# A change to a kernel

A Trainium2 kernel in Tile for eight cores. Each change is traced through the code before it is run; then its result is given, and at the end why.

## The inputs

From the reference program:

~~~python
kernel_name = 'mk_conv_seq_d1_conv_nchw512_aa349c'
_drawn_inputs = setup_float32
def setup_float32(seed: int = 0):
    np.random.seed(seed)
    _w = jnp.asarray
    def _rec_inputs():
        import jax
        import jax.numpy as jnp
        _gk = jax.random.key(0)
        x = -0.000125 + 0.9999 * jax.random.normal(jax.random.fold_in(_gk, 1), (4, 512, 128, 128), jnp.float32)
        return x
    x = _rec_inputs()
    def _L0_conv_setup():
        import jax, jax.numpy as jnp
        import numpy as np
        DIM = 512
        NB = 8
        BS = DIM // NB
        MODES = (64, 33)
        LAM = 0.01
        B, H, W = (4, 128, 128)
        def _complex_linear(zr, zi, wr, wi, br, bi):
            yr = jnp.einsum('bhwni,nij->bhwnj', zr, wr) - jnp.einsum('bhwni,nij->bhwnj', zi, wi) + br
            yi = jnp.einsum('bhwni,nij->bhwnj', zr, wi) + jnp.einsum('bhwni,nij->bhwnj', zi, wr) + bi
            return (yr, yi)
        def _softshrink(y, lam):
            return jnp.sign(y) * jnp.maximum(jnp.abs(y) - lam, 0.0)
        key = jax.random.key(0)
        ks = jax.random.split(key, 10)
        f32 = jnp.float32
        return {'x': jax.random.normal(ks[0], (B, DIM, H, W), dtype=f32), 'w1_real': jax.random.normal(ks[1], (NB, BS, BS), dtype=f32) * 0.02, 'w1_imag': jax.random.normal(ks[2], (NB, BS, BS), dtype=f32) * 0.02, 'b1_real': jax.random.normal(ks[3], (NB, BS), dtype=f32) * 0.02, 'b1_imag': jax.random.normal(ks[4], (NB, BS), dtype=f32) * 0.02, 'w2_real': jax.random.normal(ks[5], (NB, BS, BS), dtype=f32) * 0.02, 'w2_imag': jax.random.normal(ks[6], (NB, BS, BS), dtype=f32) * 0.02, 'b2_real': jax.random.normal(ks[7], (NB, BS), dtype=f32) * 0.02, 'b2_imag': jax.random.normal(ks[8], (NB, BS), dtype=f32) * 0.02, 'fuse_w': jax.random.normal(ks[9], (DIM, DIM), dtype=f32) * 0.02}
    _L0_conv_all = _L0_conv_setup()
    _L0_conv_in = {k: v for k, v in _L0_conv_all.items() if k in ('w1_real', 'w1_imag', 'b1_real', 'b1_imag', 'w2_real', 'w2_imag', 'b2_real', 'b2_imag', 'fuse_w', )}
    del _L0_conv_all
    return {
        "x": x,
        "L0_conv_w1_real": _L0_conv_in["w1_real"],
        "L0_conv_w1_imag": _L0_conv_in["w1_imag"],
        "L0_conv_b1_real": _L0_conv_in["b1_real"],
        "L0_conv_b1_imag": _L0_conv_in["b1_imag"],
        "L0_conv_w2_real": _L0_conv_in["w2_real"],
        "L0_conv_w2_imag": _L0_conv_in["w2_imag"],
        "L0_conv_b2_real": _L0_conv_in["b2_real"],
        "L0_conv_b2_imag": _L0_conv_in["b2_imag"],
        "L0_conv_fuse_w": _L0_conv_in["fuse_w"],
    }
def setup_float32(seed=0):
    import zlib
    import numpy as np
    out = dict(_drawn_inputs(seed))
    spreads = {}
    factors = {'L0_conv_w1_real': 8.0,
     'L0_conv_w1_imag': 8.0,
     'L0_conv_b1_real': 8.0,
     'L0_conv_b1_imag': 8.0,
     'L0_conv_w2_real': 8.0,
     'L0_conv_w2_imag': 8.0,
     'L0_conv_b2_real': 8.0,
     'L0_conv_b2_imag': 8.0}
    for name, (base, spread) in spreads.items():
        noise = np.random.default_rng([zlib.crc32(name.encode()), seed]).standard_normal(out[name].shape)
        drawn = base * np.exp(spread * noise) if base else spread * noise
        out[name] = jnp.asarray(drawn.astype(out[name].dtype))
    for name, factor in factors.items():
        out[name] = (out[name] * factor).astype(out[name].dtype)
    return out
def setup_inputs():
    return {k: jnp.asarray(v).astype(jnp.bfloat16) for k, v in setup_float32(0).items()}
~~~

## The kernel

This version passes the check below.

~~~python
from contextlib import ExitStack
import numpy as np
import ml_dtypes
from concourse import bass, mybir
from concourse.libnrt import PhysicalAddress, get_dma_mask_from_physical, logical_to_physical_core_id
ET = mybir.EngineType
ACT = mybir.ActivationFunctionType
ALU = mybir.AluOpType
BF = mybir.dt.bfloat16
F32 = mybir.dt.float32
GROUP = [list(range(8))]
LAM = 0.01
KW, KH = 33, 64
KWP = 5
def input_shard_spec():
    blk = (("core_a", "core_b", "hbm"), None, None)
    bias = (("core_a", "core_b", "hbm"), None)
    return {
        "L0_conv_w1_real": blk, "L0_conv_w1_imag": blk, "L0_conv_w2_real": blk, "L0_conv_w2_imag": blk,
        "L0_conv_b1_real": bias, "L0_conv_b1_imag": bias, "L0_conv_b2_real": bias, "L0_conv_b2_imag": bias,
    }
def _tables():
    n = np.arange(128)
    s = 1.0 / np.sqrt(128.0)
    th = 2 * np.pi * np.outer(n, np.arange(KH)) / 128
    tw = 2 * np.pi * np.outer(n, np.arange(KW)) / 128
    fh = np.concatenate([np.cos(th), -np.sin(th)], 1) * s
    fh2 = np.concatenate([np.concatenate([fh[p::2], fh[p::2]], 0) for p in (0, 1)], 1)
    fw = np.concatenate([np.cos(tw), np.sin(tw)], 1) * s
    ident = np.eye(128)
    c, i = np.cos(th).T * s, np.sin(th).T * s
    gri = np.concatenate([np.concatenate([c, -i], 0), np.concatenate([i, c], 0)], 1)
    gir = np.concatenate([np.concatenate([-i, c], 0), np.concatenate([c, i], 0)], 1)
    iw = np.zeros((128, 128))
    for kw in range(KW):
        a = (1.0 if kw == 0 else 2.0) * s
        iw[10 + 2 * kw] = a * np.cos(tw[:, kw])
        iw[11 + 2 * kw] = -a * np.sin(tw[:, kw])
    return np.concatenate([fh2, fw, ident, gri, gir, iw], 1).astype(ml_dtypes.bfloat16)
def _phys(arm, rank):
    return logical_to_physical_core_id(arm.logical - arm.logical % 8 + rank, arm.node_id_4)
def kernel(tc, ins, outs):
    nc = tc.nc
    out = outs[0]
    x = ins["x"]
    tab_d = nc.inline_tensor(_tables(), name="tab")
    zero_d = nc.inline_tensor(np.zeros((10, 8192), ml_dtypes.bfloat16), name="zero")
    with ExitStack() as es:
        pool = lambda name, bufs, **k: es.enter_context(tc.tile_pool(name=name, bufs=bufs, **k))
        const = pool("const", 1)
        p_t1 = pool("t1", 1)
        p_ck = pool("ck", 2)
        p_ex = pool("ex", 1)
        p_mine = pool("mine", 7)
        ps_a = pool("psa", 5, space=bass.MemoryType.PSUM)
        ps_o = pool("pso", 3, space=bass.MemoryType.PSUM)
        tab = const.tile([128, tab_d.shape[1]], BF, name="tabs")
        fh, cw, sw, ident = tab[:, 0:256], tab[:, 256:289], tab[:, 289:322], tab[:, 322:450]
        gri, gir, iw = tab[:, 450:706], tab[:, 706:962], tab[0:80, 962:1090]
        xa = const.tile([128, 32, 2, 128], BF, name="xa")
        xs_t = [const.tile([128, 4, 2048], BF, name=f"xs{i}") for i in range(2)]
        tok = const.tile([128, 32], BF, name="tok")
        ntok = [0]
        stage = const.tile([128, 2048], BF, name="stage")
        NS = 6
        slots_t = [const.tile([128, 7, 512], BF, name=f"slots{i}") for i in range(NS)]
        dr_t = [const.tile([128, 8, KWP * KH], BF, name=f"dr{i}") for i in range(2)]
        gd_t = [const.tile([80, 16, 512], BF, name=f"gd{i}") for i in range(2)]
        def load_xa(b, n, g0, g1, buf=xa):
            w = 32 // n
            for arm in tc.SwitchCoreId([ET.SP], n=128):
                for g in range(g0, g1):
                    for half in range(2):
                        c0 = 64 * (arm.logical % 8) + 32 * half + w * g
                        nc.sync.dma_start(
                            out=buf[64 * half:64 * half + 64, w * g:w * g + w, :, :].rearrange("p c r w -> p c (r w)"),
                            in_=x[b, c0:c0 + w, :, :].rearrange("c (p r) w -> p c (r w)", r=2))
        def load_xs(b):
            for arm in tc.SwitchCoreId([ET.SP], n=128):
                h0 = 16 * (arm.logical % 8)
                for ct in range(0, 4, 2):
                    nc.sync.dma_start(
                        out=xs_t[b % 2][:, ct:ct + 2, :],
                        in_=x[b, 128 * ct:128 * ct + 256, h0:h0 + 16, :].rearrange("(t c) h w -> c t (h w)", t=2))
        def mark():
            t = ntok[0]
            ntok[0] += 1
            nc.vector.memset(tok[:, t:t + 1], 0.0)
            return t
        def piece(kind, b, p):
            buf = xa if kind == "xa" else xs_t[b % 2]
            for arm in tc.SwitchCoreId([ET.Pool], n=128):
                rank = arm.logical % 8
                if rank == 0:
                    continue
                if kind == "xa":
                    for half in range(2):
                        c0 = rank * 64 + 32 * half + 8 * p
                        nc.gpsimd.dma_start(
                            out=buf[64 * half:64 * half + 64, 8 * p:8 * p + 8, :, :].rearrange("p c r w -> p c (r w)"),
                            in_=x[b, c0:c0 + 8, :, :].rearrange("c (p r) w -> p c (r w)", r=2))
                else:
                    nc.gpsimd.dma_start(
                        out=buf[:, p, :], in_=x[b, 128 * p:128 * p + 128, 16 * rank:16 * rank + 16, :].rearrange("c h w -> c (h w)"))
        feeds = []
        def feed_credit(kind, b, n=1):
            f = len(feeds)
            t = mark()
            feeds.append((kind, b, n))
            buf = xa if kind == "xa" else xs_t[b % 2]
            first = 1
            for arm in tc.SwitchCoreId([ET.Pool], n=128):
                if arm.logical % 8 == 0:
                    masks = [get_dma_mask_from_physical(int(arm) % 128, _phys(arm, k)) for k in range(first, first + 4)]
                    total = sum(bin(m).count("1") for m in masks)
                    for i, m in enumerate(masks):
                        pa = PhysicalAddress.from_phys(_phys(arm, first + i), node_id=arm.node_id_4)
                        cc.remote_sem_update(s_fcredit[f], pid=pa.pnc, routing_id=pa.rid, release=[tok[:, t:t + 1]] if i == 0 else [],
                                             dma_engine_mask=m, local_sem=l_fcredit)
                    cc.wait_inc(l_fcredit, total, block_collective=True)
                    total = sum(bin(get_dma_mask_from_physical(p, int(arm) % 128)).count("1") for p in [_phys(arm, k) for k in range(first, first + 4)])
                    cc.wait_inc(s_feed[f], n * total, acquire=[buf[:]])
                q = arm.logical % 8 - first
                if not 0 <= q < 4:
                    continue
                if kind == "xa":
                    for half in range(2):
                        c0 = 32 * half + 8 * q
                        nc.gpsimd.dma_start(
                            out=stage[64 * half:64 * half + 64, :].rearrange("p (c f) -> p c f", c=8),
                            in_=x[b, c0:c0 + 8, :, :].rearrange("c (p r) w -> p c (r w)", r=2))
                else:
                    nc.gpsimd.dma_start(out=stage[:], in_=x[b, 128 * q:128 * q + 128, 0:16, :].rearrange("c h w -> c (h w)"))
        def feed(part=0):
            f = len(feeds) - 1
            kind, b, n = feeds[f]
            buf = xa if kind == "xa" else xs_t[b % 2]
            first = 1
            for arm in tc.SwitchCoreId([ET.Pool], n=128):
                rank = arm.logical % 8
                here, root = int(arm) % 128, _phys(arm, 0)
                q = rank - first
                mine = 0 <= q < 4
                if mine:
                    mask = get_dma_mask_from_physical(here, root)
                    back = get_dma_mask_from_physical(root, here)
                    if part == 0:
                        cc.wait_inc(s_fcredit[f], bin(back).count("1"), block_collective=True)
                    pa = PhysicalAddress.from_phys(root, node_id=arm.node_id_4)
                    if kind == "xa":
                        cs = slice(8 // n * part, 8 // n * (part + 1))
                        src = stage[:].rearrange("p (c r w) -> p c r w", c=8, r=2)[:, cs, :, :]
                        dst = buf[:, 8 * q + cs.start:8 * q + cs.stop, :, :]
                    else:
                        cs = slice(2048 // n * part, 2048 // n * (part + 1))
                        src, dst = stage[:, cs], buf[:, q, cs]
                    cc.remote_dma(dst, src, remote_sem=s_feed[f], pid=pa.pnc, routing_id=pa.rid, dma_engine_mask=mask, local_sem=l_feed[f])
        def feed_settle():
            f = len(feeds) - 1
            first = 1
            for arm in tc.SwitchCoreId([ET.Pool], n=128):
                if 0 <= arm.logical % 8 - first < 4:
                    mask = get_dma_mask_from_physical(int(arm) % 128, _phys(arm, 0))
                    cc.wait_inc(l_feed[f], feeds[f][2] * bin(mask).count("1"), acquire_for_writing=[stage[:]], block_collective=True)
        flip = [0]
        def evict(o, i):
            flip[0] ^= 1
            if flip[0]:
                nc.scalar.copy(out=o, in_=i)
            else:
                nc.vector.tensor_copy(o, i)
        es.enter_context(tc.manual_schedule(engines={ET.PE, ET.Activation, ET.DVE, ET.SP, ET.Pool}))
        cc = es.enter_context(tc.collective(
            replica_groups=GROUP, shared_outs=[t[:] for t in slots_t + dr_t + gd_t + xs_t + [xa, tok]], sems=8 * NS + 34))
        left = list(cc.sems)
        take = lambda n: [left.pop(0) for _ in range(n)]
        s_data = [take(7) for _ in range(NS)]
        s_credit, s_x1, s_x2 = take(NS), take(4), take(8)
        l_data, l_x, s_feed, s_fcredit = take(6), take(2), take(4), take(4)
        l_credit, l_fcredit = take(1)[0], take(1)[0]
        l_feed = take(4)
        BL = nc.gpsimd.remote_dma_broadcast_local_sem_inc
        open_x, open_g = [], []
        def settle_g():
            while open_g:
                src = open_g.pop()
                if src is None:
                    continue
                for arm in tc.SwitchCoreId([ET.Pool], n=128):
                    if arm.logical % 8:
                        cc.wait_inc(l_x[1], BL * src[1], acquire_for_writing=[src[0][:]], block_collective=True)
        def settle_x():
            while open_x:
                sem, src = open_x.pop()
                cc.wait_inc(sem, BL, acquire_for_writing=[src], block_collective=True)
        warm = const.tile([128, 1], F32, name="warm")
        nc.vector.memset(warm[:], 0.0)
        nc.scalar.activation(warm[:], warm[:], ACT.Gelu)
        nc.sync.dma_start(out=tab[:, 0:256], in_=tab_d[:, 0:256])
        gs0 = p_ex.tile([128, KWP * 2, 512], BF, name="gs")
        early = gs0[:, 0:8, :].rearrange("p a (c r w) -> p (a c) r w", c=2, r=2)
        load_xa(0, 4, 0, 2, early)
        load_xa(0, 4, 2, 4)
        nc.sync.dma_start(out=tab[:, 256:1090], in_=tab_d[:, 256:1090])
        fwt = [stage[:, 1024 * t:1024 * t + 1024].rearrange("p (t c) -> p t c", t=2) for t in range(2)]
        for t in range(2):
            nc.sync.dma_start(out=fwt[t], in_=ins["L0_conv_fuse_w"][256 * t:256 * t + 256, :].rearrange("(t p) c -> p t c", p=128))
        w1 = const.tile([128, 128], BF, name="w1")
        w2 = const.tile([128, 128], BF, name="w2")
        bb = const.tile([128, 2], BF, name="bb")
        for col, r, i in ((0, "L0_conv_b1_real", "L0_conv_b1_imag"), (1, "L0_conv_b2_real", "L0_conv_b2_imag")):
            nc.gpsimd.dma_start(out=bb[0:64, col:col + 1], in_=ins[r][0, :].unsqueeze(1))
            nc.gpsimd.dma_start(out=bb[64:128, col:col + 1], in_=ins[i][0, :].unsqueeze(1))
        for q, w, r, i in ((nc.gpsimd, w1, "L0_conv_w1_real", "L0_conv_w1_imag"), (nc.sync, w2, "L0_conv_w2_real", "L0_conv_w2_imag")):
            q.dma_start(out=w[0:64, 0:64], in_=ins[r][0, :, :])
            q.dma_start(out=w[64:128, 64:128], in_=ins[r][0, :, :])
            q.dma_start(out=w[0:64, 64:128], in_=ins[i][0, :, :])
            q.dma_start(out=w[64:128, 0:64], in_=ins[i][0, :, :])
        load_xs(0)
        dd = const.tile([128, 8 * KWP, KH], BF, name="dd")
        nc.vector.memset(dd[:, 0:KWP, :], 0.0)
        nc.vector.memset(dd[:, KWP + KW:, :], 0.0)
        b1 = const.tile([128, 1], F32, name="b1")
        b2p = const.tile([128, 1], F32, name="b2p")
        b2m = const.tile([128, 1], F32, name="b2m")
        nid = const.tile([128, 128], BF, name="nid")
        wt = const.tile([128, 4, 512], BF, name="wt")
        wn = const.tile([128, 2, 4, 512], BF, name="wn")
        def prep_small():
            for w in (w1, w2):
                nc.vector.tensor_scalar(out=w[64:128, 0:64], in0=w[64:128, 0:64], scalar1=-1.0, scalar2=None, op0=ALU.mult)
            nc.vector.tensor_copy(b1[:], bb[:, 0:1])
            nc.vector.tensor_scalar(out=nid[:], in0=ident, scalar1=-1.0, scalar2=None, op0=ALU.mult)
            nc.vector.tensor_scalar(out=b2p[:], in0=bb[:, 1:2], scalar1=-1.0, scalar2=LAM, op0=ALU.mult, op1=ALU.add)
            nc.vector.tensor_scalar(out=b2m[:], in0=bb[:, 1:2], scalar1=-1.0, scalar2=-LAM, op0=ALU.mult, op1=ALU.add)
        def prep(ct):
            sl = slice(128 * ct, 128 * ct + 128)
            ps = ps_o.tile([128, 512], F32, name="po")
            for ot in range(4):
                o = slice(128 * ot, 128 * ot + 128)
                nc.tensor.matmul(ps[:, o], lhsT=fwt[ot // 2][:, ot % 2, sl], rhs=ident, start=True, stop=True)
            nc.vector.tensor_copy(wn[:, 0, ct, :], ps[:])
        def prep_plus():
            nc.scalar.copy(out=wt[:], in_=wn[:, 0, :, :])
            for ct in range(4):
                sl = slice(128 * ct, 128 * ct + 128)
                nc.vector.tensor_tensor(out=wt[:, ct, sl], in0=wt[:, ct, sl], in1=ident, op=ALU.add)
        def prep_swap():
            nc.sync.dma_start(out=wn[64:128, 1, :, :], in_=wn[0:64, 0, :, :])
            nc.sync.dma_start(out=wn[0:64, 1, :, :], in_=wn[64:128, 0, :, :])
        def s1(b):
            t1 = p_t1.tile([128, KH, 3, 64], BF, name="t1")
            def neg(q):
                if b == 0:
                    nc.scalar.mul(out=t1[:, :, 2, 8 * q:8 * q + 8], in_=t1[:, :, 0, 8 * q:8 * q + 8], mul=-1.0)
                else:
                    nc.vector.tensor_scalar(out=t1[:, :, 2, 8 * q:8 * q + 8], in0=t1[:, :, 0, 8 * q:8 * q + 8], scalar1=-1.0, scalar2=None, op0=ALU.mult)
                nc.vector.tensor_scalar(out=t1[:, :, 2, 32 + 8 * q:40 + 8 * q], in0=t1[:, :, 0, 32 + 8 * q:40 + 8 * q], scalar1=-1.0, scalar2=None, op0=ALU.mult)
            def step(g):
                pa = [ps_a.tile([128, 4, 2, KH], F32, name="ps") for _ in range(2)]
                for j in range(4):
                    for r in range(2):
                        for half in range(2):
                            p = slice(64 * half, 64 * half + 64)
                            nc.tensor.matmul(pa[half][:, j, :, :], lhsT=(early if b == 0 and g < 4 else xa)[p, 4 * g + j, r, :], rhs=fh[p, 128 * r:128 * r + 128], start=r == 0, stop=r == 1)
                for half in range(2):
                    c = slice(32 * half + 4 * g, 32 * half + 4 * g + 4)
                    evict(t1[:, :, 0:2, c].rearrange("w k r c -> w r k c"), pa[half][:].rearrange("w c r k -> w r k c"))
                if g % 2:
                    neg(g // 2)
            return t1, [lambda g=g: step(g) for g in range(8)]
        def s2_mlp(b, t1):
            zs, hs = {}, {}
            def s2(g):
                ps = ps_a.tile([128, 8, KW], F32, name="ps")
                z = p_ck.tile([128, 8, KW], BF, name="z", bufs=4)
                for j in range(8):
                    kh = 8 * g + j
                    nc.tensor.matmul(ps[:, j, :], lhsT=t1[:, kh, 0:2, :], rhs=cw, start=True, stop=False)
                    nc.tensor.matmul(ps[:, j, :], lhsT=t1[:, kh, 1:3, :], rhs=sw, start=False, stop=True)
                nc.scalar.copy(out=z[:], in_=ps[:])
                zs[g] = z
            def l1(g):
                ps = ps_a.tile([128, 8, KW], F32, name="ps")
                h = p_ck.tile([128, 8, KW], BF, name="h", bufs=2)
                nc.tensor.matmul(ps[:], lhsT=w1[:], rhs=zs[g][:], start=True, stop=True)
                nc.scalar.activation(h[:], ps[:], ACT.Gelu, bias=b1[:], scale=1.0)
                hs[g] = h
            late = []
            def finish():
                for g, d, t, z in late:
                    o = dd[:, KWP:KWP + KW, 8 * g:8 * g + 8].rearrange("c w h -> c h w")
                    nc.vector.tensor_tensor(out=t[:] if z else o, in0=d[:], in1=t[:], op=ALU.subtract)
                    if z:
                        nc.vector.tensor_tensor(out=o, in0=t[:], in1=z[:], op=ALU.subtract)
                late.clear()
            def l2(g):
                h, z = hs.pop(g), zs.pop(g)
                y = ps_a.tile([128, 8, KW], F32, name="ps")
                t = p_ck.tile([128, 8, KW], F32, name="t", bufs=3)
                nc.tensor.matmul(y[:], lhsT=w2[:], rhs=h[:], start=True, stop=True)
                d = y
                if b == 0:
                    d = ps_o.tile([128, 8, KW], F32, name="po")
                    nc.tensor.matmul(d[:], lhsT=w2[:], rhs=h[:], start=True, stop=False)
                    nc.tensor.matmul(d[:], lhsT=nid[:], rhs=z[:], start=False, stop=True)
                    z = None
                if b == 0 and g == 7:
                    finish()
                nc.vector.tensor_scalar(out=t[:], in0=y[:], scalar1=b2m[:], scalar2=b2p[:], op0=ALU.max, op1=ALU.min)
                if b == 0 and g < 7:
                    finish()
                late.append((g, d, t, z))
                if b or g == 7:
                    finish()
            def step(i):
                if i < 8:
                    s2(i)
                if 0 <= i - 1 < 8:
                    l1(i - 1)
                if 0 <= i - 2 < 8:
                    l2(i - 2)
            return [lambda i=i: step(i) for i in range(10)]
        def exchange1(b):
            dr = dr_t[b % 2]
            settle_x()
            inc = cc.remote_dma_broadcast_einops(
                dr[:], dd[:].rearrange("p (s k) h -> p s (k h)", s=8), remote_sem=s_x1[b], rearrange="R p S f -> S p R f", local_sem=l_x[0])
            open_x.append((l_x[0], dd[:]))
            cc.wait_inc(s_x1[b], inc, acquire=[dr[:]])
        def fuse(b, parts=1, sends=1):
            W = 512 // parts
            V = W // sends
            gs = []
            st = {}
            lo, hi = slice(0, 64), slice(64, 128)
            def move(o, px, py, c):
                nc.scalar.copy(out=o[lo, c], in_=px[lo, c])
                nc.vector.tensor_copy(o[hi, c], py[hi, c])
            def fstep(part, k):
                dr = dr_t[b % 2]
                if not gs:
                    gs.append(p_ex.tile([128, KWP * 2, 512], BF, name="gs"))
                two = k + 1 < KWP
                px, py = [ps_a.tile([128, W], F32, name="ps") for _ in range(2)]
                s0 = slice(k * KH, k * KH + KH)
                s1_ = slice((k + 1) * KH, (k + 2) * KH) if two else s0
                c0, c1 = (slice(0, W), slice(0, W)) if two else (slice(0, W // 2), slice(W // 2, W))
                for R in range(8):
                    f = dict(start=R == 0, stop=R == 7)
                    w = lambda p, t, c: wn[p, t, R // 2, W * part + c.start:W * part + c.stop]
                    nc.tensor.matmul(px[lo, c0], lhsT=dr[lo, R, s0], rhs=w(lo, R % 2, c0), **f)
                    nc.tensor.matmul(py[hi, c0], lhsT=dr[hi, R, s0], rhs=w(hi, 1 - R % 2, c0), **f)
                    nc.tensor.matmul(px[hi, c1], lhsT=dr[lo, R, s1_], rhs=w(lo, R % 2, c1), **f)
                    nc.tensor.matmul(py[lo, c1], lhsT=dr[hi, R, s1_], rhs=w(hi, 1 - R % 2, c1), **f)
                f0 = p_ck.tile([128, W], BF, name="f0")
                move(f0, px, py, c0)
                if two:
                    f1 = p_ck.tile([128, W], BF, name="f1")
                    move(f1, py, px, c1)
                    st[part, k], st[part, k + 1] = [(f0, gri, c0)], [(f1, gir, c1)]
                else:
                    move(f0, py, px, c1)
                    st[part, k] = [(f0, gri, c0), (f0, gir, c1)]
            def gstep(part, k):
                todo = st.pop((part, k))
                for ri in range(2):
                    ps = ps_a.tile([128, W], F32, name="ps")
                    for f, tb, c in todo:
                        nc.tensor.matmul(ps[:, c], lhsT=tb[:, 128 * ri:128 * ri + 128], rhs=f[:, c], start=True, stop=True)
                    evict(gs[0][:, 2 * k + ri, W * part:W * part + W], ps[:])
            def send(part, v):
                o = slice(W * part + V * v, W * part + V * v + V)
                gd = gd_t[b % 2]
                if part == 0 and v == 0:
                    settle_x()
                sem = s_x2.pop(0)
                for arm in tc.SwitchCoreId([ET.Pool], n=128):
                    if arm.logical % 8:
                        cc.remote_dma_broadcast_einops(
                            gd[:, :, o], gs[0][:, :, o], remote_sem=sem, rearrange="R (S a) j o -> S (R j) a o", local_sem=l_x[1])
                cc.wait_inc(sem, 14, acquire=[gd[:, :, o]])
                open_g.append((gs[0], parts * sends) if part == parts - 1 and v == sends - 1 else None)
            F = lambda p, k: (lambda: fstep(p, k))
            G = lambda p, *ks: (lambda: [gstep(p, k) for k in ks])
            return [f for p in range(parts) for f in
                    [F(p, 0), F(p, 2), G(p, 0, 1), F(p, 4), G(p, 2, 3), G(p, 4)] + [lambda p=p, v=v: send(p, v) for v in range(sends)]]
        def emit(b):
            st = {}
            def dense(i):
                ot, ch = i // 4, i % 4
                o = slice(128 * ot, 128 * ot + 128)
                ps = ps_o.tile([128, 512], F32, name="po")
                for ct in range(4):
                    nc.tensor.matmul(ps[:], lhsT=wt[:, ct, o], rhs=xs_t[b % 2][:, ct, 512 * ch:512 * ch + 512], start=ct == 0, stop=False)
                st[i] = ps
            def fin(i):
                ot, ch = i // 4, i % 4
                o = slice(128 * ot, 128 * ot + 128)
                gd = gd_t[b % 2]
                mine = p_mine.tile([128, 512], BF, name="mine")
                ps = st.pop(i)
                for r in range(4):
                    nc.tensor.matmul(ps[:, 128 * r:128 * r + 128], lhsT=gd[:, 4 * ch + r, o], rhs=iw, start=False, stop=r == 3)
                evict(mine[:], ps[:])
                gather(b, ot, ch, mine)
            def step(i):
                if i + 1 < 16 and i + 1 not in st:
                    dense(i + 1)
                fin(i)
            return [lambda: dense(0), lambda: dense(1)] + [lambda i=i: step(i) for i in range(16)]
        turn = [0]
        LAG = 4
        mines = []
        def gather(b, ot, ch, mine):
            n = turn[0]
            turn[0] += 1
            mines.append(mine)
            slots, data, credit = slots_t[n % NS], s_data[n % NS], s_credit[n % NS]
            for arm in tc.SwitchCoreId([ET.Pool, ET.SP], n=128):
                rank = arm.logical % 8
                here, root = int(arm) % 128, _phys(arm, 0)
                if rank == 0:
                    masks = [get_dma_mask_from_physical(here, _phys(arm, k)) for k in range(1, 8)]
                    if n >= NS:
                        if n > NS:
                            cc.wait_inc(l_credit, sum(bin(m).count("1") for m in masks), block_collective=True)
                        for k in range(1, 8):
                            pa = PhysicalAddress.from_phys(_phys(arm, k), node_id=arm.node_id_4)
                            cc.remote_sem_update(credit, pid=pa.pnc, routing_id=pa.rid, release=[slots[:]] if k == 1 else [],
                                                 dma_engine_mask=masks[k - 1], local_sem=l_credit)
                        if n == 63:
                            cc.wait_inc(l_credit, sum(bin(m).count("1") for m in masks), block_collective=True)
                    for k in range(1, 8):
                        got = bin(get_dma_mask_from_physical(_phys(arm, k), here)).count("1")
                        cc.wait_inc(data[k - 1], got, acquire=[slots[:, k - 1, :]])
                    rows = out[b, 128 * ot:128 * ot + 128, :, :].rearrange("c (k q h) w -> c k q (h w)", k=8, q=4)
                    nc.sync.dma_start(out=rows[:, 0, ch, :], in_=mine[:])
                    for k in range(1, 8, 2):
                        nc.sync.dma_start(out=rows[:, k:min(k + 2, 8), ch, :], in_=slots[:, k - 1:min(k + 1, 7), :])
                else:
                    mask = get_dma_mask_from_physical(here, root)
                    if n >= NS:
                        back = get_dma_mask_from_physical(root, here)
                        cc.wait_inc(credit, bin(back).count("1"), block_collective=True)
                    if n >= LAG:
                        cc.wait_inc(l_data[(n - LAG) % 6], bin(mask).count("1"), acquire_for_writing=[mines[n - LAG][:]], block_collective=True)
                    pa = PhysicalAddress.from_phys(root, node_id=arm.node_id_4)
                    cc.remote_dma(slots[:, rank - 1, :], mine[:], remote_sem=data[rank - 1], pid=pa.pnc, routing_id=pa.rid, dma_engine_mask=mask,
                                  local_sem=l_data[n % 6])
                    if n == 63:
                        for m in range(n - LAG + 1, n + 1):
                            cc.wait_inc(l_data[m % 6], bin(mask).count("1"), acquire_for_writing=[mines[m][:]], block_collective=True)
        run = lambda fs: [f() for f in fs]
        def merge(*lists):
            at = sorted((((i + 0.5) / len(l), n, i) for n, l in enumerate(lists) for i in range(len(l))))
            return [lists[n][i] for _, n, i in at]
        def pieces(kind, b):
            return [lambda p=p: piece(kind, b, p) for p in range(4)]
        t1, st = s1(0)
        run(st)
        prep_small()
        for ct in range(3):
            prep(ct)
        mid = s2_mlp(0, t1)
        run(mid[0:1])
        prep(3)
        prep_swap()
        load_xa(1, 2, 0, 1)
        run(mid[1:])
        exchange1(0)
        prep_plus()
        nc.vector.memset(xa[:, 16:32, 0, 0:1], 0.0)
        load_xa(1, 2, 1, 2)
        for g in gd_t:
            nc.sync.dma_start(out=g[0:10, :, :], in_=zero_d[:, :].rearrange("p (a o) -> p a o", a=16))
        for arm in tc.SwitchCoreId([ET.SP], n=128):
            if arm.logical % 8 == 0:
                for ct in range(0, 4, 2):
                    nc.sync.dma_start(
                        out=xs_t[1][:, ct:ct + 2, :],
                        in_=x[1, 128 * ct:128 * ct + 256, 0:16, :].rearrange("(t c) h w -> c t (h w)", t=2))
        e = emit(0)
        t1, st = s1(1)
        run(st[0:2])
        e[0]()
        fg = fuse(0, 2)
        run(fg[0:7])
        run(fg[7:9])
        e[1]()
        e = e[2:]
        run(e[0:1])
        run(fg[9:11])
        run(e[1:2])
        run(fg[11:])
        run(st[2:5])
        run(e[2:3])
        run(st[5:6])
        run(e[3:4])
        run(st[6:8])
        feed_credit("xa", 2, 4)
        mid = s2_mlp(1, t1)
        ld = pieces("xa", 2)
        run(merge(e[4:7], mid[0:5], ld[0:2]))
        feed(0)
        run(merge(e[7:9], mid[5:8], ld[2:3]))
        feed(1)
        run(merge(e[9:10], mid[8:], ld[3:4]))
        for b in range(4):
            if b == 3:
                run(e[2:])
                break
            if b > 0:
                mid = s2_mlp(b + 1, t1)
                feed_settle()
                feed_credit("xs", b + 1, 4)
                ld = pieces("xs", b + 1)
                run(merge(e[2:4], mid[0:3], ld[0:1]))
                for p in range(4):
                    feed(p)
                    run([e[4 + p]] + mid[3 + 2 * p:5 + 2 * p] + ld[1 + p:2 + p])
            settle_g()
            exchange1(b + 1)
            m = 10 if b == 0 else 8
            if b == 0:
                run(e[10:11])
                feed(2)
                run(e[11:12])
                feed(3)
                run(merge(e[12:14], pieces("xs", 1)))
            elif b == 1:
                run(e[8:9])
                feed_settle()
                feed_credit("xa", 3, 4)
                ld = pieces("xa", 3)
                run(e[9:10] + ld[0:1])
                for p in range(2):
                    feed(p)
                    run(e[10 + p:11 + p] + ld[p + 1:p + 2])
                fg = fuse(2, 1, 2)
                run(fg[0:2])
                feed(2)
                run(e[12:13] + ld[3:4])
                run(fg[2:4])
                feed(3)
                run(e[13:14])
            else:
                run(e[8:14])
            if b != 1:
                fg = fuse(b + 1, 1, 2)
                run(fg[0:4])
            run(fg[4:7])
            run(e[14:15])
            run(fg[7:8])
            e1 = emit(b + 1)
            e1[0]()
            run(e[15:])
            e = e1[2:]
            if b < 2:
                t1, st = s1(b + 2)
                run(st[0:4])
                run(e[0:1])
                run(st[4:6])
                run(e[1:2])
                run(st[6:8])
            else:
                run(e[0:2])
        feed_settle()
        settle_g()
        settle_x()
~~~

## The check

Each version is built for the chip and then run in the instruction-level simulator with its race detector on. The run must end, and the outputs must be finite and agree with the reference within bounds. A version can fail by a data race, a semaphore race, a deadlock, NaN or inf, wrong values, a read of memory that it has not written, or a refusal by the build. The simulator fills memory that was never written with NaN and refuses most reads of bytes that still belong to an earlier tile. Tile gives a tile its slot at its first write; tiles of one tag take their slots in the order in which the code first writes them, while other ready work may be reordered; a deadlock over slots is found when the kernel is built. The race detector takes semaphore waits and drains, with what follows from them, as order. Queue order serves between TensorE's matmuls and transposes, except in the row-tile case below; on another engine it does not order a compute instruction's write after an earlier compute instruction's read, whatever the distance. It also counts as data races, when nothing orders them, two engines on one PSUM bank and 32-partition quadrant, reads included; two matmuls from different row tiles of one tiling mode into one bank and quadrant; and two Pool instructions in which different Q7 cores both read or both write the same 16 partitions, the cores being counted from each operand's start partition. A wait on an engine's compute instruction covers its earlier compute instructions. Most reads of SBUF or PSUM bytes last written under another tensor's name are refused, padding included.

## Change 1, to the kernel above

~~~diff
--- before.py
+++ after.py
@@ -115,11 +115,11 @@
                     total = sum(bin(m).count("1") for m in masks)
                     for i, m in enumerate(masks):
                         pa = PhysicalAddress.from_phys(_phys(arm, first + i), node_id=arm.node_id_4)
-                        cc.remote_sem_update(s_fcredit[f], pid=pa.pnc, routing_id=pa.rid, release=[tok[:, t:t + 1]] if i == 0 else [],
+                        cc.remote_sem_update(s_fcredit[f % 2], pid=pa.pnc, routing_id=pa.rid, release=[tok[:, t:t + 1]] if i == 0 else [],
                                              dma_engine_mask=m, local_sem=l_fcredit)
                     cc.wait_inc(l_fcredit, total, block_collective=True)
                     total = sum(bin(get_dma_mask_from_physical(p, int(arm) % 128)).count("1") for p in [_phys(arm, k) for k in range(first, first + 4)])
-                    cc.wait_inc(s_feed[f], n * total, acquire=[buf[:]])
+                    cc.wait_inc(s_feed[f % 2], n * total, acquire=[buf[:]])
                 q = arm.logical % 8 - first
                 if not 0 <= q < 4:
                     continue
@@ -145,7 +145,7 @@
                     mask = get_dma_mask_from_physical(here, root)
                     back = get_dma_mask_from_physical(root, here)
                     if part == 0:
-                        cc.wait_inc(s_fcredit[f], bin(back).count("1"), block_collective=True)
+                        cc.wait_inc(s_fcredit[f % 2], bin(back).count("1"), block_collective=True)
                     pa = PhysicalAddress.from_phys(root, node_id=arm.node_id_4)
                     if kind == "xa":
                         cs = slice(8 // n * part, 8 // n * (part + 1))
@@ -154,14 +154,14 @@
                     else:
                         cs = slice(2048 // n * part, 2048 // n * (part + 1))
                         src, dst = stage[:, cs], buf[:, q, cs]
-                    cc.remote_dma(dst, src, remote_sem=s_feed[f], pid=pa.pnc, routing_id=pa.rid, dma_engine_mask=mask, local_sem=l_feed[f])
+                    cc.remote_dma(dst, src, remote_sem=s_feed[f % 2], pid=pa.pnc, routing_id=pa.rid, dma_engine_mask=mask, local_sem=l_feed)
         def feed_settle():
             f = len(feeds) - 1
             first = 1
             for arm in tc.SwitchCoreId([ET.Pool], n=128):
                 if 0 <= arm.logical % 8 - first < 4:
                     mask = get_dma_mask_from_physical(int(arm) % 128, _phys(arm, 0))
-                    cc.wait_inc(l_feed[f], feeds[f][2] * bin(mask).count("1"), acquire_for_writing=[stage[:]], block_collective=True)
+                    cc.wait_inc(l_feed, feeds[f][2] * bin(mask).count("1"), acquire_for_writing=[stage[:]], block_collective=True)
         flip = [0]
         def evict(o, i):
             flip[0] ^= 1
@@ -171,14 +171,13 @@
                 nc.vector.tensor_copy(o, i)
         es.enter_context(tc.manual_schedule(engines={ET.PE, ET.Activation, ET.DVE, ET.SP, ET.Pool}))
         cc = es.enter_context(tc.collective(
-            replica_groups=GROUP, shared_outs=[t[:] for t in slots_t + dr_t + gd_t + xs_t + [xa, tok]], sems=8 * NS + 34))
+            replica_groups=GROUP, shared_outs=[t[:] for t in slots_t + dr_t + gd_t + xs_t + [xa, tok]], sems=5 * NS + 27))
         left = list(cc.sems)
         take = lambda n: [left.pop(0) for _ in range(n)]
-        s_data = [take(7) for _ in range(NS)]
+        s_data = [take(4) for _ in range(NS)]
         s_credit, s_x1, s_x2 = take(NS), take(4), take(8)
-        l_data, l_x, s_feed, s_fcredit = take(6), take(2), take(4), take(4)
-        l_credit, l_fcredit = take(1)[0], take(1)[0]
-        l_feed = take(4)
+        l_data, l_x, s_feed, s_fcredit = take(6), take(2), take(2), take(2)
+        l_credit, l_fcredit, l_feed = take(3)
         BL = nc.gpsimd.remote_dma_broadcast_local_sem_inc
         open_x, open_g = [], []
         def settle_g():
@@ -431,9 +430,9 @@
                                                  dma_engine_mask=masks[k - 1], local_sem=l_credit)
                         if n == 63:
                             cc.wait_inc(l_credit, sum(bin(m).count("1") for m in masks), block_collective=True)
-                    for k in range(1, 8):
-                        got = bin(get_dma_mask_from_physical(_phys(arm, k), here)).count("1")
-                        cc.wait_inc(data[k - 1], got, acquire=[slots[:, k - 1, :]])
+                    for k in range(1, 8, 2):
+                        got = sum(bin(get_dma_mask_from_physical(_phys(arm, j), here)).count("1") for j in range(k, min(k + 2, 8)))
+                        cc.wait_inc(data[k // 2], got, acquire=[slots[:, k - 1:min(k + 1, 7), :]])
                     rows = out[b, 128 * ot:128 * ot + 128, :, :].rearrange("c (k q h) w -> c k q (h w)", k=8, q=4)
                     nc.sync.dma_start(out=rows[:, 0, ch, :], in_=mine[:])
                     for k in range(1, 8, 2):
@@ -446,7 +445,7 @@
                     if n >= LAG:
                         cc.wait_inc(l_data[(n - LAG) % 6], bin(mask).count("1"), acquire_for_writing=[mines[n - LAG][:]], block_collective=True)
                     pa = PhysicalAddress.from_phys(root, node_id=arm.node_id_4)
-                    cc.remote_dma(slots[:, rank - 1, :], mine[:], remote_sem=data[rank - 1], pid=pa.pnc, routing_id=pa.rid, dma_engine_mask=mask,
+                    cc.remote_dma(slots[:, rank - 1, :], mine[:], remote_sem=data[(rank - 1) // 2], pid=pa.pnc, routing_id=pa.rid, dma_engine_mask=mask,
                                   local_sem=l_data[n % 6])
                     if n == 63:
                         for m in range(n - LAG + 1, n + 1):
~~~

### Trace

1. The diff, hunk by hunk.
   - `feed_credit`: `s_fcredit[f]` becomes `s_fcredit[f % 2]` and `s_feed[f]` becomes `s_feed[f % 2]`, on core 0's sending and waiting sides.
   - `feed`: the senders' credit wait becomes `s_fcredit[f % 2]`. The `remote_dma` uses `s_feed[f % 2]` and a single `l_feed`.
   - `feed_settle`: waits on the single `l_feed`.
   - Semaphore pool: `sems=8 * NS + 34` becomes `5 * NS + 27`. `s_data` takes 4 per slot instead of 7, `s_feed` and `s_fcredit` take 2 each, and `l_credit, l_fcredit, l_feed = take(3)`.
   - `gather`, root: one wait per pair of senders on `data[k // 2]`, acquiring `slots[:, k - 1:min(k + 1, 7), :]`.
   - `gather`, sender: `remote_sem=data[(rank - 1) // 2]`.
   - No tile, tag, PSUM bank, engine operand or DMA shape changes.

2. Does the pool hold exactly what is taken? NS = 6, so the new total is 30 + 27 = 57. The takes are 6·4 = 24 for `s_data`, 6 + 4 + 8 = 18 for `s_credit, s_x1, s_x2` (42), 6 + 2 + 2 + 2 = 12 (54), then 3 (57). The old total was 82, and its takes were 42 + 18 + 18 + 2 and 4 less the overlap: 42 + 6 + 4 + 8 + 6 + 2 + 4 + 4 + 1 + 1 + 4 = 82. Both are exact, so `left.pop(0)` never meets an empty list. `s_x2` loses 2 entries in each of four fuse calls, 8 in all. `l_feed` is now one semaphore, and both of its uses have dropped the index. Closed.

3. Do sender and root agree on the pair index? Senders: ranks 1 and 2 give `(rank - 1) // 2` = 0, 3 and 4 give 1, 5 and 6 give 2, 7 gives 3. Root: k = 1, 3, 5, 7 gives `k // 2` = 0, 1, 2, 3. The count for k = 1 sums the masks of j = 1, 2; for k = 7, `range(7, 8)` gives core 7 alone. The acquired rows are 0:2, 2:4, 4:6 and 6:7, the same rows that the four output DMAs read: `slots[:, k - 1:min(k + 1, 7), :]`. Each sender increments by the popcount of `get_dma_mask_from_physical(here, root)`, which is the term the root sums. The indices and counts match.

4. Can a pair's wait be met by the wrong increments, say core 1's next-lap data standing in for core 2's? The Trainium skill's DMA page gives this hazard: with two DMAs in flight on one semaphore, an intermediate count does not tell whose bytes landed.
   - First lap, n = 0: cores 1 and 2 each send once into `data[0]` of slot 0. The root's wait needs the sum of both, so it requires both full contributions.
   - Next use of slot 0, n = 6: a sender first does `cc.wait_inc(credit, ...)` with `block_collective=True`, since n >= NS. The root sends that credit with `release=[slots[:]]` for k == 1; its later updates follow it.
   - That release covers the readers of the whole slot, which are the four output DMAs, and each of those follows the pair wait for its rows. So core 1's n = 6 increment cannot begin until the root's n = 0 wait on cores 1 and 2 has been met.
   - Middle, n = 30, and last, n = 63 (slot 3, previous use 57): the same chain, one credit per reuse.
   At most one send of each core is outstanding per slot, and the wait takes the whole sum. Closed by the credit.

5. Does pairing introduce a cycle? The root now waits for two senders before the first row pair is stored. Formerly too the store of a row pair read the rows of both its senders, so it needs the same set of arrivals. Neither sender waits on its partner: core 2's send depends on its own `mine`, `l_data` and credit. No new edge appears.

6. Which feeds share a semaphore? `feed_credit` is called four times: f = 0 is xa 2, f = 1 is xs 2 (b = 1), f = 2 is xa 3 (b = 1), f = 3 is xs 3 (b = 2). So f = 0 and 2 share `s_feed[0]` and `s_fcredit[0]`, and f = 1 and 3 share index 1. All have n = 4 parts.

7. Can f = 2's credit reach a sender before its f = 0 credit wait? Core 0 sends the f = 2 credit with `release=[tok[:, t:t + 1]]`, written by a DVE memset in `mark()`. That memset is issued after `s1(2)`, all eight steps of which run at the end of b = 0. Those steps read `xa`, acquired by the f = 0 wait on `4 * total`. Reaching that count requires every part from every sender, and each sender's part 0 comes after its credit wait. So all four old credit waits are done. The same chain shows that the f = 2 data increments follow the f = 0 data wait. Each step evicts two halves, alternating ScalarE and VectorE, so VectorE holds an evict in every step, the last one included, ahead of the memset. Closed.

8. f = 1 and f = 3 are less obvious: their buffers differ, `xs_t[0]` for b = 2 and `xs_t[1]` for b = 3, so no reuse of one buffer forces the order. Is f = 1's wait still before f = 3's credit? In b = 1, `e1 = emit(2)` runs `e1[0]()`, and `dense(0)` reads `xs_t[0][:, ct, ...]` for all four ct, hence after the f = 1 wait. Then `s1(3)` steps follow on TensorE, each with a VectorE evict that waits on later matmuls. The skill's TensorE page states that matmuls start and complete in program order. Only then, in b = 2, come `feed_settle()` and `feed_credit("xs", 3, 4)` with its VectorE memset, whose completion the release requires. So f = 3's credit, and the sends it allows, come after the f = 1 wait. The order holds by way of TensorE and VectorE.

9. Single `l_feed`: can one feed's local increments meet another's settle? Settles stand at the start of b = 1 (f = 0), before the f = 2 credit (f = 1), at the start of b = 2 (f = 2) and at the end (f = 3). Each waits for 4·popcount with `block_collective=True` ahead of the next feed's sends on the same core. One feed is outstanding at a time, and the count is its whole sum. `stage` is refilled only after that wait, through `acquire_for_writing`. Clean.

10. `l_fcredit` keeps its wait for `total` right after its four updates, and its index did not change. `l_data[n % 6]` and the final loop at n == 63 are untouched.

11. Weighing. No buffer changes its meaning, and every shared semaphore has its earlier wait forced before its next increment. The riskiest place is `s_feed[1]` shared by f = 1 and f = 3, where no common buffer orders the two. The line that closes it is `release=[tok[:, t:t + 1]]`, on a VectorE memset behind evicts of matmuls issued after emit(2)'s `dense(0)`. Next is the paired `data[k // 2]`, closed by the per-slot credit. The forecast is that this version passes; the remaining doubt is a semaphore race.

Verdict before the run: it passes the check (chance of passing: 89 in 100).

### Result

The version passed the check.

## Why change 1 passed

A near version failed with a semaphore race:

~~~text
concourse.bass_interp.WorkerRaceCondition: Worker process crashed during simulation: 2 (exit code 1), 3 (exit code 1), 4 (exit code 1), 5 (exit code 1)
Worker 2 raised bass_rust.SemaphoreRace: core 0 (I-20977) increments semaphore 155:collective_54_88 from 32 to 48 and is ordered neither after Pool (I-174217)'s wait for it >= 32 nor after core 0 (I-15286) (incremented it to 32), which that wait counted: on hardware it may land first and be what that wait saw instead.
(The other workers' errors are in this exception's `raised`, and on stderr.)
~~~

From that version to this one (the hunks that bear on the fault; one other is left out):

~~~diff
--- before.py
+++ after.py
@@ -116,9 +116,9 @@
                     for i, m in enumerate(masks):
                         pa = PhysicalAddress.from_phys(_phys(arm, first + i), node_id=arm.node_id_4)
-                        cc.remote_sem_update(s_fcredit, pid=pa.pnc, routing_id=pa.rid, release=[tok[:, t:t + 1]] if i == 0 else [],
+                        cc.remote_sem_update(s_fcredit[f % 2], pid=pa.pnc, routing_id=pa.rid, release=[tok[:, t:t + 1]] if i == 0 else [],
                                              dma_engine_mask=m, local_sem=l_fcredit)
                     cc.wait_inc(l_fcredit, total, block_collective=True)
                     total = sum(bin(get_dma_mask_from_physical(p, int(arm) % 128)).count("1") for p in [_phys(arm, k) for k in range(first, first + 4)])
-                    cc.wait_inc(s_feed, n * total, acquire=[buf[:]])
+                    cc.wait_inc(s_feed[f % 2], n * total, acquire=[buf[:]])
                 q = arm.logical % 8 - first
                 if not 0 <= q < 4:
@@ -146,5 +146,5 @@
                     back = get_dma_mask_from_physical(root, here)
                     if part == 0:
-                        cc.wait_inc(s_fcredit, bin(back).count("1"), block_collective=True)
+                        cc.wait_inc(s_fcredit[f % 2], bin(back).count("1"), block_collective=True)
                     pa = PhysicalAddress.from_phys(root, node_id=arm.node_id_4)
                     if kind == "xa":
@@ -172,11 +172,11 @@
         es.enter_context(tc.manual_schedule(engines={ET.PE, ET.Activation, ET.DVE, ET.SP, ET.Pool}))
         cc = es.enter_context(tc.collective(
-            replica_groups=GROUP, shared_outs=[t[:] for t in slots_t + dr_t + gd_t + xs_t + [xa, tok]], sems=5 * NS + 25))
+            replica_groups=GROUP, shared_outs=[t[:] for t in slots_t + dr_t + gd_t + xs_t + [xa, tok]], sems=5 * NS + 27))
         left = list(cc.sems)
         take = lambda n: [left.pop(0) for _ in range(n)]
         s_data = [take(4) for _ in range(NS)]
         s_credit, s_x1, s_x2 = take(NS), take(4), take(8)
-        l_data, l_x = take(6), take(2)
-        l_credit, l_fcredit, l_feed, s_feed, s_fcredit = take(5)
+        l_data, l_x, s_feed, s_fcredit = take(6), take(2), take(2), take(2)
+        l_credit, l_fcredit, l_feed = take(3)
         BL = nc.gpsimd.remote_dma_broadcast_local_sem_inc
         open_x, open_g = [], []
~~~

The weakest place is the sharing of credit semaphores between feeds. A sender's wait on `s_fcredit[f % 2]` has `block_collective=True`, so it runs as a Pool wait and holds that core's later sends. Core 0's next credit on the same semaphore must not be able to land before that wait's own credit. Each reuse comes two feeds later.

f = 2's credit releases `tok`, whose VectorE memset follows evicts of `s1(2)`. Those matmuls read `xa`, which waits for all of f = 0's data, and each sender's data follows its credit wait. f = 3's memset likewise follows `dense(0)` of `emit(2)`, which reads `xs_t[0]` and so waits for f = 1's data.

The near version has one `s_fcredit`, so f = 2 follows f = 1 directly. In b = 1, `feed_credit("xa", 3, 4)` runs before `e1[0]()`. Core 0's `cc.wait_inc(s_feed[f % 2], ...)` (there `s_feed`) executes nothing; the later accesses to `xs_t[0]` that it holds come afterwards.

The message reports core 0's step from 32 to 48, ordered neither after the Pool wait for 32 nor after the step to 32. At 16 per credit the step from 32 to 48 is the third credit, so it is f = 2 against f = 1. Of the two feed semaphores only `s_fcredit` is incremented by core 0, and the 54 in the message's name fits it: counted from 0, it is number 54, the last of the 55 semaphores which that version takes.

The deciding rule, from the message, is that a new increment must be ordered after the wait that counted the previous one, or after that previous increment. That `wait_inc` by default only declares a count explains why core 0's feed wait did not order it here.

On a chip. No chip run of this version is shown, and a pass in the simulator leaves that open.

The trace in hindsight. The forecast was right. Steps 7 and 8 decided it: they follow each reused credit back through buffer reads, TensorE and the VectorE memset to the senders' earlier waits. Step 2 is false in one count: "its takes were 42 + 18 + 18 + 2 and 4 less the overlap". There is no overlap, and the second 18 is 6 + 2 + 4 + 4 = 16; 42 + 18 + 16 + 2 + 4 = 82. The itemised sum after it is right. The result settles the doubt about a semaphore race in step 11 for the simulator. The near run shows that one adjacent pair, f = 1 and f = 2, lacks the order which steps 7 and 8 found for alternate feeds.

To carry over. When credit semaphores are merged across feeds, check for each reuse that the sender already depends on data sent after the receiver's previous credit wait, or that the new credit is ordered in another way after that wait or after the credits it counted; a `cc.wait_inc` with only `acquire=` by default only declares a count and does not itself hold the next credit.
